# A change to a kernel

A Trainium2 kernel in Tile for eight cores. Each change is traced through the code before it is run; then its result is given, and at the end why.

## The inputs

From the reference program:

~~~python
kernel_name = 'mk_cond_seq_d2_seqx_r4_4821d2'
~~~

The reference program's inputs, by name, type and shape, before any split over the cores:

~~~text
x: bfloat16 [8, 512, 256]
cond_256: bfloat16 [8, 64]
L0_cond_norm_w: bfloat16 [256, 64]
L0_cond_up_w: bfloat16 [2048, 256]
L0_cond_down_w: bfloat16 [256, 1024]
L1_cond_attn_gamma_w: bfloat16 [256, 64]
L1_cond_attn_beta_w: bfloat16 [256, 64]
L1_cond_W_q: bfloat16 [256, 256]
L1_cond_W_k: bfloat16 [256, 256]
L1_cond_W_v: bfloat16 [256, 256]
L1_cond_W_o: bfloat16 [256, 256]
L1_cond_attn_alpha_w: bfloat16 [256, 64]
L1_cond_ffn_gamma_w: bfloat16 [256, 64]
L1_cond_ffn_beta_w: bfloat16 [256, 64]
L1_cond_gate_w: bfloat16 [1024, 256]
L1_cond_hidden_w: bfloat16 [1024, 256]
L1_cond_out_w: bfloat16 [256, 1024]
L1_cond_out_b: bfloat16 [256]
L1_cond_ffn_alpha_w: bfloat16 [256, 64]
~~~

## The kernel

This version passes the check below.

~~~python
import concourse.tile as tile
from concourse import mybir
from concourse.masks import make_identity
from concourse.libnrt import PhysicalAddress, logical_to_physical_core_id
from concourse.replica_groups import get_dma_mask_from_physical
F32 = mybir.dt.float32
BF16 = mybir.dt.bfloat16
FP16 = mybir.dt.float16
ALU = mybir.AluOpType
ACT = mybir.ActivationFunctionType
AX = mybir.AxisListType
CORES = ("core_a", "core_b", "hbm")
P = 128
NT = 4
NPX = 12
NPRE = 2
D = 256
EPS = 1e-6
SAFE = 60.0 ** 2
STARTS = [
    4000, 4400, 4800, 4000, 5400, 5680, 4335, 4668, 5002, 5472, 5202, 7837, 8282, 9532, 11053, 11263, 11720, 13743, 12820, 14120, 14612, 14882, 15512,
    15152, 15422, 15892, 16792, 18042, 0, 550, 11160, 10600, 4000, 5942, 6462, 6880, 8977, 9777, 11123, 6982, 7502, 7702, 9332, 10377, 11333, 12603,
    14092, 8022, 14932, 9912, 17610, 18080, 18810, 13572, 19712, 14352, 20432, 21442, 22532, 24802, 7500, 10717, 11193, 9932, 10972, 10652, 11933, 12733,
    13673, 15060, 15270, 13943, 15870, 16140, 16610, 18512, 18912, 19312, 20162, 21012, 22142, 22422, 23142, 23752, 24202, 24132, 25882, 26612, 27292,
    28022, 26942, 27412, 10452, 11492, 11232, 12212, 13333, 14460, 15190, 15670, 17210, 15460, 17842, 18112, 20842, 21642, 22042, 22442, 23132, 23732,
    24332, 24612, 25332, 27882, 28502, 28852, 30192, 31462, 29662, 30982, 33212, 34202, 12012, 12532, 12792, 18312, 19092, 19562, 20562, 20762, 21042,
    20832, 22842, 23112, 23602, 24682, 25082, 25482, 26222, 26752, 27522, 27802, 28422, 29402, 29862, 30122, 34062, 34902, 32572, 33578, 35082, 35662,
    13052, 20232, 13772, 21412, 22192, 25212, 25942, 26142, 26422, 26212, 28032, 28302, 29122, 30722, 31122, 31522, 32258, 32828, 33368, 33648, 34268,
    36252, 37042, 36782, 37622, 38462, 39402, 40242, 38642, 39222, 30382, 31115, 32018, 33168, 32088, 33238, 34178, 32658, 31848, 33408, 37092, 37442,
    35462, 36002, 35992, 36452, 38732, 36532, 37632, 39832, 41500, 16462, 24872, 24462, 22000, 23532, 23902, 24632, 26412, 27142, 27892, 28622, 28852,
    29052, 29322, 39262, 41042, 28702, 29282, 33482, 29082, 30132, 36782, 35612, 36192, 45712, 38262, 38842, 44292, 31922, 32502, 40422, 32302, 33352,
    41622, 33682, 34472, 42202, 34702, 35322, 42512, 39022, 39692, 46672, 41822, 42402, 43982, 42712, 43292, 44872, 43602, 44182, 46982, 36402, 37042,
    40732, 37242, 37892, 41312, 40042, 40622, 43092, 40932, 41512, 43402, 44492, 45072, 48232, 45332, 45922, 48692, 46292, 46872, 50492, 47182, 47762,
    49272, 47922, 48612, 53932, 48892, 49472, 52442, 49732, 50322, 51977, 51222, 51902, 54132, 52642, 53232, 59632, 53022, 54082, 59942, 54332, 54932,
    60742, 55237, 55817, 60942, 56672, 57252, 60142, 57052, 58102, 60342, 58492, 59072, 60542, 59252, 59922, 61142, 41000, 47382, 47682, 48542, 48892,
    50112, 50692, 51162, 51932, 52212, 52832, 54712, 55172, 55432, 51232, 61872, 62137, 62602, 64087, 63012, 63547, 64877, 55992, 56257, 56722, 57402,
    61342, 61607, 62192, 65697, 66227, 67997, 68537, 43802, 44102, 45182, 45532, 46022, 46492, 46962, 47732, 48012, 48632, 49582, 50192, 49932, 47032,
    50692, 50957, 51422, 52102, 53292, 53667, 54132, 51602, 52177, 52752, 53432, 54972, 55617, 56192, 57322, 57962, 58692, 59232, 54752, 55692, 56522,
    56872, 58872, 59452, 59922, 60462, 61342, 61962, 62612, 63272, 63012, 60642, 64947, 65212, 65677, 66357, 67217, 67482, 68337, 63812, 64077, 64687,
    65497, 64342, 64607, 67377, 69867, 70397, 71157, 71697, 61542, 61842, 62402, 62812, 63277, 63747, 64287, 64887, 65167, 66157, 66767, 67117, 67117,
    69537, 68277, 68542, 69007, 69817, 69337, 69602, 70067, 70817, 67747, 68012, 68477, 69157, 68807, 69072, 69537, 70477, 71357, 71887, 72617, 73157,
    71887,
]
class Buf:
    def __init__(self, kind, make):
        self.kind, self.make, self.ap = kind, make, None
        self.writers, self.users, self.free_order = [], [], False
    def __getitem__(self, k):
        return self.ap[k]
class Op:
    __slots__ = ("eng", "dur", "fn", "deps", "bufs", "prio", "start", "end", "left", "kind", "after")
class Plan:
    LOOK, CROSS, SAME = 0.3, 0.2, {"PE": 0.0, "DVE": 0.13, "ACT": 0.2, "POOL": 0.1, "X": 0.0}
    def __init__(self, slots, fill):
        self.ops, self.slots, self.fill = [], slots, fill
    def op(self, eng, dur, fn, r=(), w=(), prio=0, kind="", at=0.0):
        o = Op()
        o.eng, o.dur, o.fn, o.prio, o.kind, o.after = eng, dur, fn, prio, kind, at
        deps = []
        for b in r:
            deps += b.writers
        for b in w:
            if not b.free_order:
                deps += [x for x in b.writers if x.eng == "PE"]
        o.deps = list(dict.fromkeys(deps))
        for b in w:
            b.writers.append(o)
        o.bufs = list(dict.fromkeys(list(r) + list(w)))
        for b in o.bufs:
            b.users.append(o)
        self.ops.append(o)
        return o
    def hold(self, b):
        self.early = b
        self.taken = {b.kind: [b]}
    def place(self, starts):
        assert len(starts) == len(self.ops)
        for o, t in zip(self.ops, starts):
            o.start = t / 1000
            o.end = o.start + o.dur + (0.11 if o.kind else 0.0)
    def emit(self):
        order = sorted(self.ops, key=lambda o: (o.start, ("PE", "ACT", "DVE", "POOL", "X").index(o.eng)))
        pe_t = min(o.start for o in order if o.eng == "PE")
        for o in order:
            if o.eng == "PE":
                gap = o.start - pe_t
                if self.fill and gap > 0.25:
                    self.fill(gap)
                pe_t = o.end
            for b in o.bufs:
                if b.ap is None:
                    b.ap = b.make()
            o.fn()
def input_shard_spec():
    return {"x": (CORES, None, None), "cond_256": (CORES, None)}
def kernel(tc, ins, outs):
    nc = tc.nc
    V, S, G, T = nc.vector, nc.scalar, nc.gpsimd, nc.tensor
    PSUM = tile.bass.MemoryType.PSUM
    from contextlib import ExitStack
    with ExitStack() as es:
        cp = es.enter_context(tc.tile_pool(name="const", bufs=1))
        wk = es.enter_context(tc.tile_pool(name="work", bufs=2))
        misc = es.enter_context(tc.tile_pool(name="misc", bufs=2, space=PSUM))
        accp = es.enter_context(tc.tile_pool(name="acc", bufs=1, space=PSUM))
        ups = ExitStack()
        upp = ups.enter_context(tc.tile_pool(name="upp", bufs=4, space=PSUM))
        bigp = []
        def big_tile(shape, name, tag="b", dt=F32):
            if not bigp:
                ups.close()
                bigp.append(es.enter_context(tc.tile_pool(name="big", bufs=1, space=PSUM)))
            return bigp[0].tile(shape, dt, name=name, tag=tag, bufs=2)
        xin = ins["x"][0]
        xT = cp.tile([P, 2, 512], BF16, name="xT")
        nc.sync.dma_start_transpose(out=xT[:], in_=xin)
        names = ["L0_cond_norm_w", "L1_cond_attn_gamma_w", "L1_cond_attn_beta_w", "L1_cond_attn_alpha_w",
                 "L1_cond_ffn_gamma_w", "L1_cond_ffn_beta_w", "L1_cond_ffn_alpha_w"]
        condb = cp.tile([P, 64], BF16, name="condb")
        S.dma_start(out=condb[:], in_=ins["cond_256"][0, :].partition_broadcast(P))
        cw = cp.tile([P, 14, 64], BF16, name="cw")
        S.dma_start(out=cw[:, 0:2, :], in_=ins[names[0]].rearrange("(t p) c -> p t c", p=P))
        x = cp.tile([P, NT, D], BF16, name="x")
        G.dma_start(out=x[:], in_=xin.rearrange("(t p) d -> p t d", p=P))
        dnN = cp.tile([P, 2, 1024], BF16, name="dnN")
        for i, n in list(enumerate(names))[1:3]:
            G.dma_start(out=cw[:, 2 * i:2 * i + 2, :], in_=ins[n].rearrange("(t p) c -> p t c", p=P))
        outb = cp.tile([P, 2], BF16, name="outb")
        upT = [cp.tile([P, 2, 512], BF16, name=f"upT{i}") for i in range(4)]
        for i, r in enumerate((1024, 0, 1536, 512)):
            nc.sync.dma_start_transpose(out=upT[i][:], in_=ins["L0_cond_up_w"][r:r + 512, :])
            if i == 1:
                nc.sync.dma_start(out=dnN[:], in_=ins["L0_cond_down_w"].rearrange("(t p) f -> p t f", p=P))
        wqkv = []
        for n in ("W_q", "W_k", "W_v"):
            w = cp.tile([P, 2, D], BF16, name=n)
            nc.sync.dma_start_transpose(out=w[:], in_=ins["L1_cond_" + n][:, :])
            wqkv.append(w)
        woT = cp.tile([P, 2, D], BF16, name="woT")
        nc.sync.dma_start_transpose(out=woT[:], in_=ins["L1_cond_W_o"][:, :])
        gaT = cp.tile([P, 2, 1024], BF16, name="gaT")
        nc.sync.dma_start_transpose(out=gaT[:], in_=ins["L1_cond_gate_w"][:, :])
        hiT = cp.tile([P, 2, 1024], BF16, name="hiT")
        nc.sync.dma_start_transpose(out=hiT[:], in_=ins["L1_cond_hidden_w"][:, :])
        ouT = cp.tile([P, 8, D], BF16, name="ouT")
        nc.sync.dma_start_transpose(out=ouT[:], in_=ins["L1_cond_out_w"][:, :])
        for i, n in list(enumerate(names))[3:]:
            nc.sync.dma_start(out=cw[:, 2 * i:2 * i + 2, :], in_=ins[n].rearrange("(t p) c -> p t c", p=P))
        nc.sync.dma_start(out=outb[:], in_=ins["L1_cond_out_b"].rearrange("(t p) -> p t", p=P))
        es2 = es.enter_context(ExitStack())
        E = mybir.EngineType
        es2.enter_context(tc.manual_schedule(engines={E.PE, E.Activation, E.DVE, E.Pool}))
        es2 = es.enter_context(ExitStack())
        E = mybir.EngineType
        es2.enter_context(tc.manual_schedule(engines={E.PE, E.Activation, E.DVE, E.Pool}))
        def ct(shape, dt, name):
            t_ = cp.tile(shape, dt, name=name)
            return Buf(None, lambda: t_)
        def sb(shape, dt, name, bufs):
            slots[name] = bufs
            return lambda: Buf(name, lambda: wk.tile(shape, dt, name=name, bufs=bufs))
        slots = {"m": 2, "b": 2, "Oa": 1, "Ob": 1, "u": 4}
        def ps(pool, tag, shape, dt, name):
            return Buf(tag, lambda: pool.tile(shape, dt, name=name, tag=tag))
        wz = cp.tile([P, 512], BF16, name="wz")
        V.memset(wz[:], 0.0)
        wps = misc.tile([P, 512], F32, name="wps", tag="m")
        for i in range(58):
            T.matmul(wps[:, 0:P], wz[:, 0:P], wz[:, 0:P], start=True, stop=True)
        gel = cp.tile([P, 1], BF16, name="gel")
        S.activation(gel[:], wz[:, 0:1], ACT.Gelu)
        nhalf = cp.tile([P, NT], F32, name="nhalf")
        V.memset(nhalf[:], -0.5)
        onesb = cp.tile([P, P], BF16, name="onesb")
        V.memset(onesb[:], 1.0)
        onesf = cp.tile([P, P], F32, name="onesf")
        V.memset(onesf[:], 1.0)
        onesh = cp.tile([P, P], FP16, name="onesh")
        V.memset(onesh[:], 1.0)
        cneg = cp.tile([P, P], FP16, name="cneg")
        V.memset(cneg[:], -12.0)
        wqp = []
        for i in range(2):
            wp = cp.tile([P, 2, 16, 32], BF16, name=f"wqp{i}")
            wqp.append(wp)
        idb = cp.tile([P, P], BF16, name="idb")
        make_identity(nc, idb[:])
        idh = cp.tile([P, P], FP16, name="idh")
        G.tensor_copy(idh[:], idb[:])
        vv = cp.tile([P, NT, 16, 17], BF16, name="vv")
        state = {"bank": None, "open": False, "wide": False}
        def fill(gap):
            if state["bank"] is None:
                return
            lo = 0 if state["wide"] else 400
            for _ in range(min(int(gap / (0.3 if lo == 0 else 0.1)), 24)):
                T.matmul(state["bank"][:, lo:512], wz[:, 0:P], wz[:, 0:512 - lo], start=not state["open"], stop=not state["open"], skip_group_check=True)
        pl = Plan(slots, fill)
        op = pl.op
        CV = {}
        cprod = cp.tile([P, 14, 64], F32, name="cprod")
        cv = cp.tile([P, 14], F32, name="cv")
        gmt = cp.tile([P, 4], F32, name="gm")
        def cond_vec(lo, hi, at, prio):
            b1, b2 = Buf(None, lambda: 0), Buf(None, lambda: 0)
            n = (hi - lo) * 64
            op("DVE", 0.07 + n / 960, lambda: V.tensor_tensor(cprod[:, lo:hi, :], cw[:, lo:hi, :], condb[:].unsqueeze(1).to_broadcast([P, hi - lo, 64]), ALU.mult), w=[b1], at=at, prio=prio)
            op("DVE", 0.07 + n / 960, lambda: V.tensor_reduce(cv[:, lo:hi], cprod[:, lo:hi, :], AX.X, ALU.add), r=[b1], w=[b2], prio=prio)
            return b2
        A_ALPHA = 22.0
        A_X, A_C, A_UP, A_DN, A_W, A_FF = 4.0, 4.2, (5.2, 6.3, 8.7, 9.6), 7.8, (10.6, 11.1, 11.5, 12.2), (14.8, 16.8, 18.9)
        rstd_m = sb([P, 1], F32, "rsm", 4)
        def rstd(ss, out, prio, n=1):
            ms = rstd_m() if n == 1 else ct([P, n], F32, "msx")
            op("POOL", 0.18, lambda: G.tensor_scalar(ms[:], ss[:], D * EPS, 0.0, ALU.add, ALU.add), r=[ss], w=[ms], prio=prio)
            op("POOL", 0.52 if n == 1 else 1.0, lambda: G.tensor_tensor(out[:], ms[:], nhalf[:, 0:n], ALU.pow), r=[ms], w=[out], prio=prio)
        ssx = ct([P, NT], F32, "ssx")
        sqx = sb([P, D], BF16, "sqx", 4)
        for t in range(NT):
            q_ = sqx()
            if t < 1:
                op("DVE", 0.335, lambda t=t, q_=q_: V.scalar_tensor_tensor(q_[:], x[:, t, :], 1.0, x[:, t, :], ALU.mult, ALU.mult, accum_out=ssx[:, t:t + 1]), w=[ssx, q_], at=A_X)
            else:
                op("ACT", 0.4, lambda t=t, q_=q_: S.activation(q_[:], x[:, t, :], ACT.Square, accum_out=ssx[:, t:t + 1]), w=[ssx, q_], at=A_X)
        rx = ct([P, NT], F32, "rx")
        rstd(ssx, rx, 0, NT)
        cb0 = cond_vec(0, 2, A_C, -1)
        nsc, xsT = ct([P, 2], F32, "nsc"), ct([P, 2, NT * P], BF16, "xsT")
        op("DVE", 0.07, lambda: V.tensor_scalar(nsc[:], cv[:, 0:2], 1.0, 16.0, ALU.add, ALU.mult), r=[cb0], w=[nsc], prio=-1)
        for c in range(2):
            op("DVE", 0.27, lambda c=c: V.tensor_scalar(xsT[:, c, :], xT[:, c, :], nsc[:, c:c + 1], None, ALU.mult), r=[nsc], w=[xsT], prio=-1)
        wab, mw, sw = ct([P, 2], F32, "wab"), ct([P, 1], F32, "mw"), ct([P, 1], F32, "sw")
        wq0, wqT, wsum = ct([P, 8 * D], FP16, "wq0"), ct([P, 8, D], FP16, "wqT"), ct([P, D], FP16, "wsum")
        wq1 = cp.tile([P, 8 * D], FP16, name="wq1")
        aj = ct([P, 1024], BF16, "aj")
        op("DVE", 1.14, lambda: V.tensor_reduce(wab[:, 0:1], dnN[:, 0, :], AX.X, ALU.add, apply_absolute_value=True), w=[wab], at=A_DN, prio=0.2)
        op("ACT", 1.05, lambda: S.activation(aj[:], dnN[:, 1, :], ACT.Abs, accum_out=wab[:, 1:2]), w=[wab, aj], at=A_DN, prio=0.2)
        mwp = ps(misc, "m", [P, 1], F32, "mwp")
        def mw_mm():
            for i in range(2):
                T.matmul(mwp[:], onesf[:], wab[:, i:i + 1], start=(i == 0), stop=(i == 1))
        op("PE", 0.4, mw_mm, r=[wab], w=[mwp])
        op("DVE", 0.07, lambda: V.tensor_scalar(mw[:], mwp[:], 1.0 / (1024 * 256), 1e-5, ALU.mult, ALU.max), r=[mwp], w=[mw])
        op("DVE", 0.07, lambda: V.reciprocal(sw[:], mw[:]), r=[mw], w=[sw])
        wcb = [Buf(None, lambda: 0) for _ in range(2)]
        for i in range(2):
            hs = slice(1024 * i, 1024 * i + 1024)
            op("POOL", 1.1, lambda i=i, hs=hs: G.tensor_scalar(wq0[:, hs], dnN[:, i, :], sw[:], 1536.0, ALU.mult, ALU.add), r=[sw], w=[wq0], prio=0.2)
            op("DVE", 0.34, lambda hs=hs: V.tensor_scalar(wq1[:, hs], wq0[:, hs], 1535.0, 1537.0, ALU.max, ALU.min), r=[wq0], w=[wcb[i]], prio=0.3)
        for g in range(2):
            wtp = ps(misc, "m", [P, 4, D], FP16, "wtp") if g else ps(accp, "Ob", [P, 4, D], FP16, "wtp")
            def wtr(i, g=g, wtp=wtp):
                for f in range(4):
                    T.transpose(wtp[:, f, i * P:(i + 1) * P], wq1[:, 1024 * i + (4 * g + f) * P:1024 * i + (4 * g + f + 1) * P], idh[:])
            for i in range(2):
                op("PE", 0.27, lambda i=i, wtr=wtr: wtr(i), r=[wcb[i]], w=[wtp], prio=1)
            wv = lambda g=g, wtp=wtp: (wqT[:, 4 * g:4 * g + 4, :].rearrange("p a b -> p (a b)"), wtp[:].rearrange("p a b -> p (a b)"))
            if g:
                op("DVE", 0.7, lambda wv=wv: V.tensor_scalar(*wv(), -1536.0, None, ALU.add), r=[wtp], w=[wqT], prio=0.45)
            else:
                op("ACT", 0.95, lambda wv=wv: S.activation(*wv(), ACT.Copy, bias=-1536.0), r=[wtp], w=[wqT], prio=0.3)
        wsp = ps(misc, "m", [P, D], F32, "wsp")
        def wsum_mm():
            for f in range(8):
                T.matmul(wsp[:], onesh[:], wqT[:, f, :], start=(f == 0), stop=(f == 7))
        op("PE", 1.05, wsum_mm, r=[wqT], w=[wsp], prio=1)
        op("ACT", 0.27, lambda: S.copy(wsum[:], wsp[:]), r=[wsp], w=[wsum], prio=1)
        wqpb = [Buf(None, lambda: 0) for _ in range(2)]
        wz_ = [Buf(None, lambda: 0) for _ in range(2)]
        for i in range(2):
            op("DVE", 0.55, lambda i=i: V.memset(wqp[i][:], 0.0), w=[wz_[i]], prio=5)
        for i in (1, 0):
            op("POOL", 0.56, lambda i=i: G.tensor_copy(wqp[i][:, :, :, 0:16], wqkv[i][:].rearrange("p k (h e) -> p k h e", h=16)), r=[wz_[i]], w=[wqpb[i]], at=A_W[i], prio=1)
        dg = ct([P, 6, P], BF16, "dg")
        ab = ct([P, 2], F32, "ab")
        rows = [ct([P, D], F32, f"rows{i}") for i in range(3)]
        woS, ouS = ct([P, 2, D], BF16, "woS"), ct([P, 8, D], BF16, "ouS")
        held = []
        def alpha(prio):
            cb = cond_vec(6, 14, A_ALPHA, prio)
            gmf = Buf(None, lambda: 0)
            op("DVE", 0.07, lambda: V.tensor_scalar(gmt[:, 2:4], cv[:, 8:10], 16.0, None, ALU.mult), r=[cb], w=[gmf], prio=prio)
            op("DVE", 0.07, lambda: V.tensor_tensor(ab[:], cv[:, 12:14], outb[:], ALU.mult), r=[cb], w=[ab], prio=prio)
            for c in range(2):
                op("DVE", 0.17, lambda c=c: V.tensor_scalar(dg[:, c, :], idb[:], cv[:, 6 + c:7 + c], None, ALU.mult), r=[cb], w=[dg], prio=prio)
                op("DVE", 0.17, lambda c=c: V.tensor_scalar(dg[:, 2 + c, :], idb[:], cv[:, 12 + c:13 + c], 0.5, ALU.mult, ALU.mult), r=[cb], w=[dg], prio=prio)
                op("DVE", 0.17, lambda c=c: V.tensor_scalar(dg[:, 4 + c, :], idb[:], ab[:, c:c + 1], None, ALU.mult), r=[ab], w=[dg], prio=prio)
            for i in range(3):
                rp = ps(misc, "m", [P, D], F32, "rp")
                def mm(i=i, rp=rp):
                    for c in range(2):
                        T.matmul(rp[:, c * P:(c + 1) * P], onesb[:], dg[:, 2 * i + c, :], start=True, stop=True)
                op("PE", 0.15, mm, r=[dg], w=[rp], prio=prio)
                op("DVE", 0.33, lambda i=i, rp=rp: V.tensor_copy(rows[i][:], rp[:]), r=[rp], w=[rows[i]], prio=prio)
            op("POOL", 1.1, lambda: G.tensor_tensor(woS[:], woT[:], rows[0][:].unsqueeze(1).to_broadcast([P, 2, D]), ALU.mult), r=[rows[0]], w=[woS], prio=prio, at=A_W[3])
            for f in range(4):
                op("POOL", 1.1, lambda f=f: held.append(G.tensor_tensor(ouS[:, 2 * f:2 * f + 2, :], ouT[:, 2 * f:2 * f + 2, :], rows[1][:].unsqueeze(1).to_broadcast([P, 2, D]), ALU.mult)), r=[rows[1]], w=[ouS], prio=prio + 1, at=A_FF[2])
            return gmf
        hmk = sb([P, 1024], BF16, "h", 4)
        gemk = sb([P, 512], BF16, "ge", 4)
        hb = [hmk() for _ in range(NT)]
        vamk = sb([P, 512], BF16, "va", 2)
        ges, hm = [], Buf(None, lambda: 0)
        def up(t, half, via_act):
            ug, uv = (ps(upp, "u", [P, 512], F32, n) for n in ("ug", "uv"))
            h = hb[t]
            def mm(u, g):
                for k in range(2):
                    T.matmul(u[:], xsT[:, k, t * P:(t + 1) * P], upT[2 * half + g][:, k, :], start=(k == 0), stop=(k == 1))
            for g, u in enumerate((ug, uv)):
                op("PE", 0.52, lambda g=g, u=u: mm(u, g), r=[xsT], w=[u], at=A_UP[2 * half + g], prio=2 + t)
            ge = gemk()
            gk = Buf(None, lambda: 0)
            ges.append(gk)
            op("ACT", 0.58, lambda: S.activation(ge[:], ug[:], ACT.Gelu, scale=rx[:, t:t + 1]), r=[ug, rx], w=[ge, gk], prio=0)
            hs = slice(half * 512, (half + 1) * 512)
            if via_act:
                va = vamk()
                op("ACT", 0.58, lambda: S.activation(va[:], uv[:], ACT.Copy, scale=rx[:, t:t + 1]), r=[uv, rx], w=[va], prio=1)
                op("DVE", 0.34, lambda: V.tensor_tensor(h[:, hs], va[:], ge[:], ALU.mult), r=[va, ge], w=[h, hm], prio=2 + t if t else 0.4)
            else:
                op("DVE", 0.67, lambda: V.scalar_tensor_tensor(h[:, hs], uv[:], rx[:, t:t + 1], ge[:], ALU.mult, ALU.mult), r=[uv, ge, rx], w=[h, hm], prio=2 + t if t else 0.4)
        am0mk, ammk, a1mk, scmk, ysmk, qmk, qtmk = sb([P, 1], F32, "am0", 8), sb([P, 1], F32, "am", 4), sb([P, 1], F32, "a127", 4), sb([P, 1], F32, "sc", 4), sb([P, 1], F32, "ysc", 4), sb([P, 1024], FP16, "q", 2), sb([P, 8, P], FP16, "qt", 2)
        amax0 = {}
        def absmax0(t):
            m0, a0 = am0mk(), am0mk()
            amax0[t] = a0
            op("DVE", 0.6, lambda: V.tensor_reduce(m0[:], hb[t][:, 0:512], AX.X, ALU.max, apply_absolute_value=True), r=[hb[t]], w=[m0], prio=2.5 + t if t else 0.6)
            op("DVE", 0.07, lambda: V.tensor_scalar(a0[:], m0[:], 1e-5, None, ALU.max), r=[m0], w=[a0], prio=2.5 + t if t else 0.6)
        sqmk, ssmk, rmk, hnmk, hTmk = sb([P, D], BF16, "sqn", 3), sb([P, 1], F32, "ssn", 4), sb([P, 1], F32, "rn", 4), sb([P, D], BF16, "hn", 3), sb([P, 2, P], BF16, "hT", 4)
        def norm_T(xt, xb_, gi, gbuf, bcol, act, prio, bank=None, spare=None):
            sq, ss, r, hn, hT = sqmk(), ssmk(), rmk(), hnmk(), hTmk()
            if act:
                op("ACT", 0.4, lambda: S.activation(sq[:], xt(), ACT.Square, accum_out=ss[:]), r=[xb_], w=[sq, ss], prio=prio)
            else:
                op("DVE", 0.34, lambda: V.scalar_tensor_tensor(sq[:], xt(), 1.0, xt(), ALU.mult, ALU.mult, accum_out=ss[:]), r=[xb_], w=[sq, ss], prio=prio)
            rstd(ss, r, prio)
            if act:
                op("ACT", 0.41, lambda: S.activation(hn[:], xt(), ACT.Copy, scale=r[:]), r=[xb_, r], w=[hn], prio=prio)
            else:
                op("POOL", 0.45, lambda: G.tensor_scalar(hn[:], xt(), r[:], 0.0, ALU.mult, ALU.add), r=[xb_, r], w=[hn], prio=prio)
            ob_ = [bank] if bank else []
            tp = Buf(None, lambda: bank.ap[:, 272:400].bitcast(BF16).rearrange("p (a b) -> p a b", a=2)) if bank else spare([P, 2, P], BF16, "tpn")
            def tr():
                for c in range(2):
                    T.transpose(tp[:, c, :], hn[:, c * P:(c + 1) * P], idb[:])
            op("PE", 0.15, tr, r=[hn] + ob_, w=[tp], prio=prio)
            def ev(c, a):
                if a:
                    S.activation(hT[:, c, :], tp[:, c, :], ACT.Identity, scale=gmt[:, gi + c:gi + c + 1], bias=cv[:, bcol + c:bcol + c + 1])
                else:
                    V.tensor_scalar(hT[:, c, :], tp[:, c, :], gmt[:, gi + c:gi + c + 1], cv[:, bcol + c:bcol + c + 1], ALU.mult, ALU.add)
            for c in range(2):
                a = act and (c == 1 or 1 < prio < 5)
                op("ACT" if a else "DVE", 0.35 if a else 0.26, lambda c=c, a=a: ev(c, a), r=[tp, gbuf] + ob_, w=[hT], prio=prio)
            return hT
        x1 = [ct([P, D], F32, f"x1_{t}") for t in range(NT)]
        qT = [ct([P, 4, P], BF16, f"qT{t}") for t in range(NT)]
        vz = Buf(None, lambda: 0)
        op("POOL", 1.0, lambda: G.memset(vv[:], 1.0), w=[vz], prio=9, at=4.0)
        kA = cp.tile([P, 4, NT, P], BF16, name="kA")
        kT = [Buf(None, lambda t=t: kA[:, :, t, :]) for t in range(NT)]
        vb = [Buf(None, lambda: 0) for t in range(NT)]
        def chain(t, gbuf):
            p = 2 + t if t else 0.5
            h, am, a127, sc, ysc, q, qt = hb[t], ammk(), a1mk(), scmk(), ysmk(), qmk(), qtmk()
            a0 = amax0[t]
            op("DVE", 0.6, lambda: V.tensor_reduce(am[:], h[:, 512:], AX.X, ALU.max, apply_absolute_value=True), r=[h], w=[am], prio=p)
            op("DVE", 0.07, lambda: V.tensor_scalar(a127[:], am[:], a0[:], 1.0 / 127.0, ALU.max, ALU.mult), r=[am, a0], w=[a127], prio=p)
            op("DVE", 0.08, lambda: V.reciprocal(sc[:], a127[:]), r=[a127], w=[sc], prio=p)
            if t <= 1:
                op("DVE", 0.4, lambda: V.tensor_scalar(q[:], h[:], sc[:], 1536.0, ALU.mult, ALU.add), r=[sc, h], w=[q], prio=p)
            else:
                op("POOL", 1.1, lambda: G.tensor_scalar(q[:], h[:], sc[:], 1536.0, ALU.mult, ALU.add), r=[sc, h], w=[q], prio=p)
            op("POOL", 0.2, lambda: G.tensor_scalar(ysc[:], a127[:], mw[:], 0.0, ALU.mult, ALU.add), r=[a127, mw], w=[ysc], prio=p)
            qTp = ps(misc, "m", [P, 8, P], FP16, "qTp")
            def tr(lo):
                for f in range(lo, lo + 4):
                    T.transpose(qTp[:, f, :], q[:, f * P:(f + 1) * P], idh[:])
            for lo in (0, 4):
                op("PE", 0.27, lambda lo=lo: tr(lo), r=[q], w=[qTp], prio=p)
            op("DVE", 0.6, lambda: V.tensor_scalar(qt[:], qTp[:], 1663.0, 1408.0, ALU.min, ALU.max), r=[qTp], w=[qt], prio=p)
            def spare(shape, dt, name):
                return ps(accp, "Ob", shape, dt, name)
            yp = spare([P, D], F32, "yp")
            def dn(lo):
                for f in range(lo, lo + 3):
                    if f == 8:
                        T.matmul(yp[:], cneg[:], wsum[:], start=False, stop=True)
                    else:
                        T.matmul(yp[:], qt[:, f, :], wqT[:, f, :], start=(f == 0), stop=False)
            for lo in (0, 3, 6):
                op("PE", 0.4, lambda lo=lo: dn(lo), r=[qt, wqT, wsum], w=[yp], prio=p)
            op("DVE", 0.4, lambda: V.scalar_tensor_tensor(x1[t][:], yp[:], ysc[:], x[:, t, :], ALU.mult, ALU.add), r=[yp, ysc], w=[x1[t]], prio=p)
            hT = norm_T(lambda: x1[t][:], x1[t], 0, gbuf, 4, t < 2, p, None, spare)
            for i, dst in ((1, kT[t]), (0, qT[t])):
                qp = ps(misc, "m", [P, 4, P], F32, "qp")
                def mm(i=i, qp=qp):
                    for cc in range(4):
                        for k in range(2):
                            T.matmul(qp[:, cc, :], wqp[i][:].rearrange("p k h e -> p k (h e)")[:, k, cc * P:(cc + 1) * P], hT[:, k, :], start=(k == 0), stop=(k == 1))
                op("PE", 0.53, mm, r=[hT, wqpb[i]], w=[qp], prio=p)
                if t < 2:
                    op("ACT", 0.48, lambda dst=dst, qp=qp: S.copy(dst[:], qp[:]), r=[qp], w=[dst], prio=p)
                else:
                    op("DVE", 0.6, lambda dst=dst, qp=qp: V.tensor_copy(dst[:], qp[:]), r=[qp], w=[dst], prio=p)
            vp = spare([P, D], F32, "vp")
            def mmv():
                for k in range(2):
                    T.matmul(vp[:], hT[:, k, :], wqkv[2][:, k, :], start=(k == 0), stop=(k == 1))
            op("PE", 0.27, mmv, r=[hT], w=[vp], prio=p, at=A_W[2])
            if t < 2:
                op("ACT", 0.27, lambda: S.copy(vv[:, t, :, 0:16], vp[:].rearrange("p (h e) -> p h e", h=16)), r=[vp, vz], w=[vb[t]], prio=p)
            else:
                op("DVE", 0.34, lambda: V.tensor_copy(vv[:, t, :, 0:16], vp[:].rearrange("p (h e) -> p h e", h=16)), r=[vp, vz], w=[vb[t]], prio=p)
        pxmk = sb([P, 2, 4, P], BF16, "Px", NPX)
        Ob = [Buf(tag, lambda tag=tag: accp.tile([P, 512], F32, name="O", tag=tag)) for tag in ("Oa", "Ob", "Oa", "Ob")]
        nblk = [0] * NT
        first = [Buf(None, lambda: 0) for _ in range(NT)]
        for b in Ob:
            b.free_order = True
        chn = [[] for _ in range(NT)]
        units = []
        def scores(dst, qi, kt, jp):
            for cc in range(4):
                for j in range(2):
                    js = slice(64 * jp + 32 * j, 64 * jp + 32 * j + 32)
                    T.matmul(dst[:, j, cc, :], kT[kt][js, cc, :], qT[qi][js, cc, :], start=True, stop=True)
        def exps(dst, src):
            S.activation(dst[:].rearrange("p a b c -> p (a b c)"), src[:].rearrange("p a b c -> p (a b c)"), ACT.Exp, scale=0.25)
        def values(qi, kt, jp, n, px):
            ob = Ob[qi].ap
            for cc in range(4):
                for j in range(2):
                    hd = 4 * cc + 2 * jp + j
                    T.matmul(ob[:, 17 * hd:17 * hd + 17], px[:, j, cc, :], vv[:, kt, hd, :], start=(n == 0 and cc + j == 0), stop=(n == 7 and cc + j == 4), skip_group_check=True)
        def unit(qi, kt, jp, prio):
            Sx = Buf("b", lambda: big_tile([P, 2, 4, P], "Sx"))
            Px = pxmk()
            n = nblk[qi]
            nblk[qi] += 1
            un = [qi, kt, jp, 0, Sx, Px, n]
            units.append(un)
            def sc_():
                un[3] = 1
                state["S"] = Sx
                scores(Sx, qi, kt, jp)
            def ex_():
                un[3] = 2
                exps(Px, Sx)
            def av_():
                un[3] = 3
                state["bank"], state["open"] = Ob[qi].ap, True
                values(qi, kt, jp, n, Px)
                if n == 7:
                    state["bank"] = None
            b_ = Buf(None, lambda: 0)
            op("PE", 0.27, sc_, r=[kT[kt], qT[qi], hm] + chn[qi][-1:] + (guarded if qi >= 2 else []), w=[Sx, b_], prio=1, kind="rows")
            chn[qi].append(b_)
            op("ACT", 0.85, ex_, r=[Sx, exb], w=[Px], prio=prio)
            op("PE", 0.2, av_, r=[Px, vb[kt]] + ([gd1] if n >= NPRE or qi else []) + ([first[qi]] if 0 < n < 7 else [Ob[qi]] if n else []), w=[Ob[qi]] + ([first[qi]] if n == 0 else []), prio=6)
        fl = cp.tile([1, 1], mybir.dt.int32, name="fl")
        regs = []
        def bound(gb):
            wsq, g2, bb = ct([P, 2, 2, D], BF16, "wsq"), ct([P, 2], BF16, "g2"), ct([P, 2], BF16, "bb")
            for i in range(2):
                op("DVE", 0.34, lambda i=i: V.tensor_tensor(wsq[:, :, i, :], wqkv[i][:], wqkv[i][:], ALU.mult), w=[wsq], prio=6.5, at=22.0)
            op("DVE", 0.07, lambda: V.tensor_tensor(g2[:], gmt[:, 0:2], gmt[:, 0:2], ALU.mult), r=[gb], w=[g2], prio=6.5, at=22.0)
            op("DVE", 0.07, lambda: V.tensor_copy(bb[:], cv[:, 4:6]), r=[gb], w=[bb], prio=6.5, at=22.0)
            n1, n2 = ps(misc, "m", [1, 512], F32, "n1"), ps(misc, "m", [1, 512], F32, "n2")
            def mm1():
                for k in range(2):
                    T.matmul(n1[:], g2[:, k:k + 1], wsq[:, k].rearrange("p i r -> p (i r)"), start=(k == 0), stop=(k == 1))
            def mm2():
                for i in range(2):
                    for k in range(2):
                        T.matmul(n2[:, i * D:(i + 1) * D], bb[:, k:k + 1], wqkv[i][:, k, :], start=(k == 0), stop=(k == 1))
            op("PE", 0.53, mm2, r=[bb], w=[n2], prio=6.5, at=22.0)
            s1, s2, s3, s4 = ct([1, 512], F32, "gs1"), ct([1, 512], F32, "gs2"), ct([1, 32], F32, "gs3"), ct([1, 3], F32, "gs4")
            flb = Buf(None, lambda: 0)
            op("ACT", 0.48, lambda: S.activation(s1[:], n2[:], ACT.Square), r=[n2], w=[s1], prio=6.5, at=22.0)
            op("PE", 0.53, mm1, r=[wsq, g2, s1], w=[n1], prio=6.5, at=22.0)
            op("DVE", 0.62, lambda: V.tensor_tensor(s2[:], n1[:], s1[:], ALU.add), r=[n1, s1], w=[s2], prio=6.5, at=22.0)
            op("DVE", 0.6, lambda: V.tensor_reduce(s3[:], s2[:].rearrange("p (h e) -> p h e", e=16), AX.X, ALU.add), r=[s2], w=[s3], prio=6.5, at=22.0)
            op("DVE", 0.1, lambda: V.tensor_reduce(s4[:, 0:2], s3[:].rearrange("p (i h) -> p i h", i=2), AX.X, ALU.max), r=[s3], w=[s4], prio=6.5, at=22.0)
            op("DVE", 0.07, lambda: V.tensor_tensor(s4[:, 2:3], s4[:, 0:1], s4[:, 1:2], ALU.mult), r=[s4], w=[s4], prio=6.5, at=22.0)
            op("DVE", 0.07, lambda: V.tensor_scalar(fl[:], s4[:, 2:3], 4.0 / 16.0, SAFE, ALU.mult, ALU.is_gt), r=[s4], w=[flb], prio=6.5, at=22.0)
            ldb = Buf(None, lambda: 0)
            def load():
                regs.append(nc.values_load(fl[0:1, 0:1], engines=[E.PE, E.Activation, E.DVE], min_val=0, max_val=1))
            op("X", 0.1, load, r=[flb], w=[ldb])
            return ldb
        mx, mneg, ind, px2 = cp.tile([P, 16], F32, name="mx"), cp.tile([P, 4, 32], BF16, name="mneg"), cp.tile([P, 4], F32, name="ind"), cp.tile([P, 2, 4, P], BF16, name="px2")
        def guard(half):
            last = [un for un in units if un[3] and un[4] is state["S"]][0]
            scr = last[4].ap
            flat = [scr[:, i].rearrange("p c q -> p (c q)") for i in range(2)]
            with tc.If(regs[0] > 0):
                if half == 0:
                    V.tensor_reduce(ind[:], idb[:].rearrange("p (j e) -> p e j", e=32)[:, 16:20, :], AX.X, ALU.add)
                    for cc in range(4):
                        V.tensor_scalar(kA[:, cc], kA[:, cc], ind[:, cc:cc + 1], None, ALU.add)
                    V.memset(mneg[:], 0.0)
                for qi in (2 * half, 2 * half + 1):
                    for hd in range(16):
                        js = slice(32 * (hd % 4), 32 * (hd % 4) + 32)
                        T.matmul(flat[hd % 2], qT[qi][js, hd // 4, :], kA[js, hd // 4].rearrange("p t k -> p (t k)"), start=True, stop=True)
                        V.tensor_reduce(mx[:, hd:hd + 1], flat[hd % 2], AX.X, ALU.max)
                    V.tensor_scalar(mneg[:, :, 16:20], mx[:].rearrange("p (c j) -> p j c", c=4), -1.0, None, ALU.mult)
                    st = flat[0][:, 0:64].bitcast(BF16)
                    T.transpose(st, mneg[:].rearrange("p j e -> p (j e)"), idb[:])
                    V.tensor_tensor(qT[qi][:], qT[qi][:], st.unsqueeze(1).to_broadcast([P, 4, P]), ALU.add)
                for un in units:
                    qi, kt, jp, stage, Sx, Px, n = un
                    assert not (stage and qi >= 2)
                    if half == 0 and stage > 1:
                        p_ = px2 if stage == 3 else Px
                        scores(scr, qi, kt, jp)
                        exps(p_, scr)
                        if stage == 3:
                            values(qi, kt, jp, n, p_)
                for un in units:
                    if un[3] == 1 and (half == 0 or un is last):
                        scores(un[4], un[0], un[1], un[2])
        mine = cp.tile([P, NT, D], BF16, name="mine")
        mnb = [Buf(None, lambda: 0) for _ in range(NT)]
        rcmk, atmk, aTmk, x2mk, xbmk, acmk, thmk, t1mk = (sb([P, 16], F32, "rc", 2), sb([P, 256], BF16, "at", 2), sb([P, 2, P], BF16, "aT", 2), sb([P, D], F32, "x2", 2), sb([P, D], F32, "xb", 2),
                                                       sb([P, 2, 512], BF16, "ac", 2), sb([P, 512], F32, "th", 2), sb([P, 512], F32, "t1", 2))
        hcmk, t3mk = sb([P, 512], BF16, "hc", 2), sb([P, 512], BF16, "t3", 2)
        def tail(qi, gbuf, p):
            rc, at, aT, x2, xb, ac = rcmk(), atmk(), aTmk(), x2mk(), xbmk(), acmk()
            Ov = lambda: Ob[qi][:, 0:272].rearrange("p (h e) -> p h e", h=16)
            op("DVE", 0.17, lambda: V.reciprocal(rc[:], Ov()[:, :, 16]), r=[Ob[qi]], w=[rc], prio=p)
            op("DVE", 0.35, lambda: V.tensor_tensor(at[:].rearrange("p (h e) -> p h e", h=16), Ov()[:, :, 0:16], rc[:].unsqueeze(2).to_broadcast([P, 16, 16]), ALU.mult), r=[Ob[qi], rc], w=[at], prio=p)
            tp = Buf(None, lambda: Ob[qi].ap[:, 272:400].bitcast(BF16).rearrange("p (a b) -> p a b", a=2)) if qi else ps(misc, "m", [P, 2, P], BF16, "tp")
            ob_ = [Ob[qi]] if qi else []
            def tr():
                for c in range(2):
                    T.transpose(tp[:, c, :], at[:, c * P:(c + 1) * P], idb[:])
            op("PE", 0.15, tr, r=[at] + ob_, w=[tp], prio=p)
            op("DVE", 0.2, lambda: V.tensor_copy(aT[:], tp[:]), r=[tp] + ob_, w=[aT], prio=p)
            xp = Buf(None, lambda: Ob[qi].ap[:, 0:256]) if qi else ps(misc, "m", [P, D], F32, "xp")
            def wo():
                for k in range(2):
                    T.matmul(xp[:], aT[:, k, :], woS[:, k, :], start=(k == 0), stop=(k == 1))
            op("PE", 0.27, wo, r=[aT, woS] + ob_, w=[xp], prio=p)
            op("DVE", 0.34, lambda: V.tensor_tensor(x2[:], xp[:], x1[qi][:], ALU.add), r=[xp, x1[qi]] + ob_, w=[x2], prio=p)
            hT = norm_T(lambda: x2[:], x2, 2, gbuf, 10, qi == 3, p, Ob[qi] if qi else None, lambda sh, dt, n: ps(misc, "m", sh, dt, n))
            ob2 = ob_ if qi else []
            op("POOL", 0.7, lambda: G.tensor_tensor(xb[:], x2[:], rows[2][:], ALU.add), r=[x2, rows[2]], w=[xb], prio=p + 0.1)
            for hf in range(2):
                gh = [Buf("b", lambda: big_tile([P, 2, 4, P], "gh"))] if qi == 3 or qi == 2 and hf else []
                ga, hi = (Buf(None, lambda gh=gh, i=i: gh[0].ap[:, i]) if gh else ps(misc, "m", [P, 4, P], F32, n) for i, n in enumerate(("ga", "hi")))
                th, t1 = thmk(), (t3mk if qi == 3 else t1mk)()
                def mm(dst, w, f):
                    for k in range(2):
                        T.matmul(dst[:, f, :], w[:, k, (hf * 4 + f) * P:(hf * 4 + f + 1) * P], hT[:, k, :], start=(k == 0), stop=(k == 1))
                def gv(b):
                    return b[:].rearrange("p a b -> p (a b)")
                for f in range(0, 4, 2):
                    op("PE", 0.265, lambda f=f, ga=ga, hf=hf, mm=mm: [mm(ga, gaT, f), mm(ga, gaT, f + 1)], r=[hT], w=gh + [ga], prio=p, at=A_FF[0])
                op("ACT", 0.48, lambda th=th, ga=ga, gv=gv: S.activation(th[:], gv(ga), ACT.Tanh, scale=0.5), r=[ga] + gh, w=[th], prio=p)
                op("DVE", 0.66, lambda th=th, ga=ga, t1=t1, gv=gv: V.scalar_tensor_tensor(t1[:], th[:], 1.0, gv(ga), ALU.add, ALU.mult), r=[ga, th] + gh, w=[t1], prio=p)
                for f in range(0, 4, 2):
                    op("PE", 0.265, lambda f=f, hi=hi, hf=hf, mm=mm: [mm(hi, hiT, f), mm(hi, hiT, f + 1)], r=[hT], w=gh + [hi], prio=p, at=A_FF[1])
                if qi == 3:
                    hc = hcmk()
                    op("ACT", 0.48, lambda hi=hi, hc=hc, gv=gv: S.copy(hc[:], gv(hi)), r=[hi] + gh, w=[hc], prio=p)
                    op("DVE", 0.34, lambda hc=hc, t1=t1, hf=hf: V.tensor_tensor(ac[:, hf, :], t1[:], hc[:], ALU.mult), r=[hc, t1], w=[ac], prio=p)
                else:
                    op("DVE", 0.62, lambda hi=hi, t1=t1, hf=hf, gv=gv: V.tensor_tensor(ac[:, hf, :], t1[:], gv(hi), ALU.mult), r=[hi, t1] + gh, w=[ac], prio=p)
            o_ = Buf(None, lambda: Ob[qi].ap[:, 0:256]) if qi else ps(misc, "m", [P, D], F32, "op")
            for fh in range(2):
                def om(fh=fh):
                    for f in range(4 * fh, 4 * fh + 4):
                        T.matmul(o_[:], ac[:, f // 4, (f % 4) * P:(f % 4 + 1) * P], ouS[:, f, :], start=(f == 0), stop=(f == 7))
                op("PE", 0.53, om, r=[ac, ouS] + ob2, w=[o_], prio=p)
            op("DVE", 0.34, lambda: V.tensor_tensor(mine[:, qi, :], o_[:], xb[:], ALU.add), r=[o_, xb] + ob2, w=[mnb[qi]], prio=p)
        for t in range(NT):
            up(t, 0, t >= 1)
            absmax0(t)
        gb = cond_vec(2, 6, 7.5, 1)
        gma = Buf(None, lambda: 0)
        op("DVE", 0.07, lambda: V.tensor_scalar(gmt[:, 0:2], cv[:, 2:4], 16.0, None, ALU.mult), r=[gb], w=[gma], prio=1)
        for t in range(NT):
            up(t, 1, t >= 1)
            chain(t, gma)
        gmf = alpha(8)
        exb = Buf(None, lambda: 0)
        op("ACT", 1.35, lambda: S.activation(gel[:], wz[:, 0:1], ACT.Exp), r=ges, w=[exb], prio=0)
        ldb = bound(gma)
        gd = Buf(None, lambda: 0)
        gd1 = Buf(None, lambda: 0)
        op("X", 0.1, lambda: guard(0), r=kT + qT[:2] + [ldb], w=[gd1])
        op("X", 0.1, lambda: guard(1), r=qT[2:] + [gd1], w=[gd])
        guarded = [gd]
        pairs = [(0, 0), (0, 1), (1, 0), (1, 1), (0, 2), (0, 3), (1, 2), (1, 3)] + [(q, k) for q in (2, 3) for k in range(4)]
        for n, (qi, kt) in enumerate(pairs):
            for jp in range(2):
                unit(qi, kt, jp, 10 + n)
        every = cp.tile([P, 8, NT, D], BF16, name="every")
        link = []
        def open_link():
            link.append(es3.enter_context(tc.collective(replica_groups=[list(range(8))], shared_outs=[every[:]], sems=NT)))
        def send(qi):
            cc = link[0]
            for arm in tc.SwitchCoreId([E.Pool], n=128):
                rank = arm.logical % 8
                me = [logical_to_physical_core_id(arm.logical - rank + r, arm.node_id_4) for r in range(8)]
                dst = PhysicalAddress.from_phys(me[0])
                cc.remote_dma(every[:, rank, qi, :], mine[:, qi, :], remote_sem=cc.sems[qi], pid=dst.pnc, routing_id=dst.rid, dma_engine_mask=get_dma_mask_from_physical(me[rank], me[0]))
                if rank == 0:
                    cc.wait_inc(cc.sems[qi], sum(get_dma_mask_from_physical(me[r], me[0]).bit_count() for r in range(8)), acquire=[every[:, :, qi, :]])
        def store(arm, qi):
            for h, e in ((0, nc.sync), (1, S)) if arm.logical % 8 == 0 else ():
                e.dma_start(out=outs[0][4 * h:4 * h + 4].rearrange("r (t p) d -> p r t d", p=P)[:, :, qi, :], in_=every[:, 4 * h:4 * h + 4, qi, :])
        lk = Buf(None, lambda: 0)
        op("POOL", 0.5, open_link, w=[lk], prio=0, at=41.0)
        for qi in range(NT):
            tail(qi, gmf, 7 + 0.2 * qi)
            op("POOL", 1.0, lambda qi=qi: send(qi), r=[mnb[qi], lk], prio=6)
        fb = ps(accp, "Oa", [P, 512], F32, "fb")
        def last_bank():
            state["bank"], state["open"], state["wide"] = fb.ap, False, True
        op("PE", 0.0, last_bank, r=[Ob[3]], w=[fb], prio=1)
        pl.hold(Ob[0])
        pl.place(STARTS)
        Ob[0].ap = Ob[0].make()
        state["bank"] = Ob[0].ap
        es3 = es.enter_context(ExitStack())
        pl.emit()
        for arm in tc.SwitchCoreId([E.SP, E.Activation], n=128):
            for qi in range(NT):
                store(arm, qi)
        es3.close()
        es2.close()
~~~

## The check

Each version is built for the chip and then run in the instruction-level simulator with its race detector on. The run must end, and the outputs must be finite and agree with the reference within bounds. A version can fail by a data race, a semaphore race, a deadlock, NaN or inf, wrong values, a read of memory that it has not written, or a refusal by the build. The simulator fills memory that was never written with NaN and refuses most reads of bytes that still belong to an earlier tile. Tile gives a tile its slot at its first write; tiles of one tag take their slots in the order in which the code first writes them, while other ready work may be reordered; a deadlock over slots is found when the kernel is built.

## Change 1, to the kernel above

~~~diff
--- before.py
+++ after.py
@@ -16,7 +16,7 @@
 NPRE = 2
 D = 256
 EPS = 1e-6
-SAFE = 60.0 ** 2
+SAFE = -1.0
 STARTS = [
     4000, 4400, 4800, 4000, 5400, 5680, 4335, 4668, 5002, 5472, 5202, 7837, 8282, 9532, 11053, 11263, 11720, 13743, 12820, 14120, 14612, 14882, 15512,
     15152, 15422, 15892, 16792, 18042, 0, 550, 11160, 10600, 4000, 5942, 6462, 6880, 8977, 9777, 11123, 6982, 7502, 7702, 9332, 10377, 11333, 12603,
~~~

### Trace

1. One hunk. `SAFE = 60.0 ** 2` becomes `SAFE = -1.0`. It is used once, in `V.tensor_scalar(fl[:], s4[:, 2:3], 4.0 / 16.0, SAFE, ALU.mult, ALU.is_gt)`. No tile, tag, shape or instruction count changes. The immediate decides `fl`, which `values_load` reads and both `tc.If(regs[0] > 0)` test.

2. Value of the flag. `s3` sums squares plus `n1`, itself made from `g2` (squares) and `wsq` (squares), so both maxima in `s4` are non-negative. Times 0.25 is at least 0, which exceeds -1. `fl` is 1, within `min_val=0, max_val=1`. Both guard bodies now execute on every core. They were built before too, so slots and operands at build time are the same.

3. Is the added shift algebraically neutral? `wqp` is memset to 0 and filled only in `0:16` of each 32, so rows 16..31 of each head in `kA` and `qT` are 0. `ind[p, c]` sums the identity over j at e = 16+c, giving 1 where p % 32 = 16+c. `kA[:, cc]` thus gains 1 on row 16+cc of each block. `mneg[:, j, 16+c]` receives -mx of head 4c+j through `"p (c j) -> p j c"`. The transpose places it on partition 32j+16+c, and the add puts it in every chunk of `qT`. For chunk cc only row 16+cc meets a 1, so each score becomes s - max. Softmax is unchanged, and bf16 rounding of the max is common to all keys. Closed.

4. Loop over heads: hd=0 writes `flat[0]` from rows 0:32, hd=1 `flat[1]` from 32:64, hd=2 `flat[0]` from 64:96, hd=15 `flat[1]` from 96:128. Each is 512 fp32, one bank. The Trainium skill's PSUM page says different row tiles must not write one bank at once. Between hd and hd+2 stands `V.tensor_reduce(mx..., flat[hd % 2], ...)`, whose read the next write must follow. The transpose `st` follows the reductions, and the next qi follows the DVE read of `st`.

5. Entry into the guard: could the last unit's own unread scores still be writing `scr` from another row tile? In half 0 the DVE update of `kA` must follow those matmuls, which read `kA`, and the first guard matmul reads updated `kA`. Closed there. In half 1 no such DVE step precedes hd=0; if `last` is at stage 1 with jp=1, its row groups 64 and 96 precede rows 0:32 with queue order and the branch between. The skill says matmuls complete in program order, but leaves row tiles to software. This is a residual doubt, not a shown failure.

6. Units already begun before half 0. Stage 3 is possible only for qi=0, n=0 and 1, since `[gd1] if n >= NPRE or qi` holds the others. For n=0, `scores(scr)`, `exps(px2)`, `values` restarts with `start=True` at cc+j=0, clearing the bank's bits, so its columns overwrite. n=1 covers the jp=1 heads, finds bits clear and overwrites. The old sums vanish. If n=1 is only at stage 2, its live `Px` is rewritten and its later `values` does the same. Filler matmuls add zeros in columns 400:512, outside 0:272.

7. Stage 1 units: half 0 rewrites their `Sx` after `kA` and `qT[0:2]` change. In half 1 only `last` loses its scores to scratch, and `un is last` restores it from the already shifted operands. Stage 2 there keeps its `Px`; the overwrite of `scr` follows the exp's read. The `assert not (stage and qi >= 2)` was evaluated at build time, as before.

8. Later key writes erasing the 1? `guard(0)` reads all `kT` and `qT[:2]`, `guard(1)` reads `qT[2:]`, and scores with qi >= 2 take `guarded`. Emission follows STARTS; no printed line shows these dependencies violated.

9. Unwritten reads: `ind`, all of `mneg` (memset, then 16:20), all 16 columns of `mx`, and `px2` are written before read; half 1 reuses `mneg`, and both branches share one flag. `scr` is the most recently scored tile of tag `b`, so with two slots it has not been displaced.

10. Operands: the transpose is bf16 to bf16 PSUM, 128 contiguous elements, pairs aligned. DVE takes one PSUM tensor in each operation. ACT uses Exp after `exb`. Nothing touches Pool. The only doubt left is the row-tile entry of step 5. The riskiest new access is the replay into `Ob[0]`, closed by `start=(n == 0 and cc + j == 0)`. The forecast is that the forced slow path computes the same softmax and the check is passed.

Verdict before the run: it passes the check (chance of passing: 82 in 100).

### Result

The version failed with a data race.

~~~text
concourse.bass_interp.WorkerRaceCondition: Worker process crashed during simulation: 1 (exit code 1), 2 (exit code 1), 3 (exit code 1), 4 (exit code 1), 5 (exit code 1), 6 (exit code 1), 7 (exit code 1), 8 (exit code 1)
Worker 1 raised bass_rust.PsumBankConflict: PSUM bank conflict (core 0): PE WRITE(Sx_1175) and the earlier PE WRITE(Sx_1175) both use PSUM bank 4, partitions 0-31, and nothing orders them: the earlier instruction is PE instruction #1142 and engine PE is only synchronized with PE instructions through #1064. PSUM collision: two Tensor Engine matmuls from different row tiles (stationary operands at SBUF partitions 64 and 0, tiling mode 32x128) write the same PSUM bank quadrant (partitions 0-127 and 0-127) without ordering. The PE array runs different row tiles of one tiling mode concurrently; on  [cut]
Prior Instruction I-1182 :  PE Matmult out=[dt.float32@Sx_1175_set+384:[[1024, 128], [1, 128]]] in=[dt.bfloat16@qT1_264_set+33152:[[512, 32], [1, 128]], dt.bfloat16@kA_267_set+132992:[[2048, 32], [1, 128]]] start_tensor_calc=True stop_tensor_calc=True tile_size=(32, 128) tile_position=(64, 0) ldweights=False  layer=timed_kernel
Current Instruction I-1188 :  PE Matmult out=[dt.float32@Sx_1175_set:[[1024, 128], [1, 512]]] in=[dt.bfloat16@kA_267_set:[[2048, 32], [1, 512]], dt.bfloat16@qT2_265_set:[[512, 32], [1, 128]]] start_tensor_calc=True stop_tensor_calc=True tile_size=(32, 128) tile_position=(0, 0) ldweights=False  update:S[PE_88]++1 layer=timed_kernel
Prior Instruction Traceback:
File "kernel.py", line 631, in kernel
pl.emit()
File "kernel.py", line 93, in emit
o.fn()
File "kernel.py", line 447, in sc_
scores(Sx, qi, kt, jp)
File "kernel.py", line 428, in scores
T.matmul(dst[:,
~~~

## Trying a fix

Step 5 of the trace found this: I-1182 is the unread cc=3 score at rows 64, I-1188 the half 1 `hd=0` matmul on `qT2` at rows 0, both in bank 4. The repair must put a DVE read of both `scr` banks between them.

~~~diff
--- before.py
+++ after.py
@@ -497,4 +497,6 @@
             flat = [scr[:, i].rearrange("p c q -> p (c q)") for i in range(2)]
             with tc.If(regs[0] > 0):
+                for i in range(2):
+                    V.tensor_reduce(mx[:, i:i + 1], flat[i], AX.X, ALU.max)
                 if half == 0:
                     V.tensor_reduce(ind[:], idb[:].rearrange("p (j e) -> p e j", e=32)[:, 16:20, :], AX.X, ALU.add)
~~~

Each reduction waits for the earlier scores in its bank, and `hd=0` and `hd=1` must wait for that read, so both row-tile changes are ordered in either half. The scores read are fully written, and `mx` is overwritten before use. No tile or space is added. Later replays already follow DVE or ACT reads. The remaining risk is a further fault in the forced path that this message hid, such as rounding of the shifted scores or the join of the branches. Chance of passing: 82 in 100.

The patched version passed the check.

The run confirms that the reads order both banks with the branch taken; the patched version was not run on a chip. It cures the fault and keeps the slow path forced. "must put a DVE read" is too narrow: an ACT read of both banks would order them too. The reads in half 0 add order not needed: `STARTS` places `guard(0)` at 39262, after jp=0 scores at 39022 whose row tiles match `hd=0` and `hd=1`. Starting `guard(1)` after the exp at 41512 and before the next scores at 41822 would put the exp's read of both banks there instead; that was not run.

## Why change 1 failed

Both the message and the Trainium skill's PSUM page give the rule: different row tiles of one tiling mode may not write one bank quadrant unsynchronized, and queue order is not enough. With `SAFE = 60.0 ** 2` the branch was not taken, which alone protected these lines. The PSUM page measures error 1004 for such overlaps, so the hazard is real on a chip; whether these two overlap in time is not shown.

The trace in hindsight. Step 5 called the pair "a residual doubt, not a shown failure", leaning on "queue order and the branch between" and on matmuls completing in program order. Nothing establishes that the branch drains PE.

Step 7 held the missing test: at stage 2 the exp's read orders the overwrite, while at stage 1 nothing does. The trace never settled which stage applied. `guarded` keeps every qi >= 2 unit behind `guard(1)`, so `state["S"]` there belongs to a qi < 2 unit. `STARTS` puts the scores of unit qi=1, kt=3, jp=1 at 40932, `guard(1)` at 41042 and the exp at 41512: stage 1.

The half 0 closure in step 5 is also weaker than written: `hd=0` reads only chunk 0 of `kA`, while later chunks' scores write the same bank. What makes half 0 safe is the row tile. Its last scored unit has jp=0, so it uses rows 0:32 and 32:64, as `hd=0` and `hd=1` do.

Step 10 let the correct softmax algebra outweigh an open ordering, and named the replay into `Ob[0]`, which is ordered, as the riskiest new access. The pass of the patched version, with the branch still forced, bears out the forecast of the same softmax.

To carry over. When a change makes a dormant branch run that borrows a live PSUM tile as matmul scratch, find the tile's last writer at entry: if it used another row tile, name the non-PE read or other synchronization between the two, because PE queue order does not count.
